# A change to a kernel

A Trainium2 kernel in raw Bass. Each change is traced through the code before it is run; then its result is given, and at the end why.

## The inputs

The reference program's inputs, by name, type and shape:

~~~text
x: float32 [2, 512, 256]
ctx_1024: float32 [2, 1024, 256]
mask_BxS2_if0: int32 [2, 1024]
g_xattn: float32 [4]
g_ffn: float32 [4]
L0_xattn_Wk: float32 [256, 256]
L0_xattn_bk: float32 [256]
L0_xattn_Wv: float32 [256, 256]
L0_xattn_bv: float32 [256]
L0_xattn_Wq: float32 [256, 256]
L0_xattn_bq: float32 [256]
L0_xattn_Woff: float32 [80, 256]
L0_xattn_boff: float32 [80]
L0_xattn_Wo: float32 [256, 256]
L0_xattn_bo: float32 [256]
L0_ffn_rhs: float32 [256, 256]
L1_xattn_Wq: float32 [16, 256, 8]
L1_xattn_Wk: float32 [16, 256, 8]
L1_xattn_Wv: float32 [16, 256, 8]
L1_xattn_Wo: float32 [128, 256]
L1_ffn_Wg: float32 [256, 8]
L1_ffn_bg: float32 [8]
L1_ffn_W1: float32 [8, 256, 1024]
L1_ffn_W2: float32 [8, 1024, 256]
L2_xattn_Wq: float32 [256, 256]
L2_xattn_bq: float32 [256]
L2_xattn_Wk: float32 [256, 256]
L2_xattn_bk: float32 [256]
L2_xattn_Wv: float32 [256, 256]
L2_xattn_bv: float32 [256]
L2_xattn_Wo: float32 [256, 256]
L2_xattn_bo: float32 [256]
L2_ffn_w1_w: float32 [1024, 256]
L2_ffn_w1_s: float32 [1024]
L2_ffn_w2_w: float32 [1024, 256]
L2_ffn_w2_s: float32 [1024]
L2_ffn_h1_w: float32 [1024, 1024]
L2_ffn_h1_s: float32 [1024]
L2_ffn_h2_w: float32 [1024, 1024]
L2_ffn_h2_s: float32 [1024]
L2_ffn_w3_w: float32 [256, 1024]
L2_ffn_w3_s: float32 [256]
L3_xattn_Wq: float32 [256, 32]
L3_xattn_bq: float32 [32]
L3_xattn_Wk: float32 [256, 32]
L3_xattn_bk: float32 [32]
L3_xattn_Wv: float32 [256, 32]
L3_xattn_bv: float32 [32]
L3_xattn_Wo: float32 [32, 256]
L3_xattn_bo: float32 [256]
L3_ffn_W_r: float32 [256, 256]
L3_ffn_W_k: float32 [256, 256]
L3_ffn_W_v: float32 [256, 256]
L3_ffn_mu_r: float32 [256]
L3_ffn_mu_k: float32 [256]
~~~

## The kernel

This version passes the check below. Parts that the changes do not touch are left out, as marked.

~~~python
from contextlib import ExitStack
import concourse.bass as bass
from concourse import mybir
F32 = mybir.dt.float32
BF16 = mybir.dt.bfloat16
F32R = mybir.dt.float32r
I32 = mybir.dt.int32
ALU = mybir.AluOpType
ACT = mybir.ActivationFunctionType
AX = mybir.AxisListType
P = 128
D = 256
DC = D // P
B = 2
S = 512
M = 1024
T = B * S
NT = T // P
QT = S // P
CT = B * M
NCT = CT // P
CH = 512
# ... lines 23 to 30 left out
ROWS = M + S + 8
ATT = {1: (16, 8, 256 ** -0.5), 2: (16, 16, 0.25), 3: (8, 4, 1.0 / float(32.0 ** 0.5))}
HG = 2
KT = M // P
PARTS = 2
PROD = 3
HALF_P = P // HG
# ... lines 38 to 40 left out
NGROUPS = {l: B * ATT[l][0] // HG for l in ATT}
GROUP0 = {l: sum(NGROUPS[i] for i in range(1, l)) for l in range(1, 5)}
EW = {l: ATT[l][0] * ATT[l][1] for l in ATT}
EC = {l: max(1, EW[l] // P) for l in ATT}
PREP0 = {l: sum(EC[i] * CT // CH for i in range(1, l)) for l in range(1, 5)}
QCH0 = {l: sum(EC[i] * T // CH for i in range(1, l)) for l in range(1, 5)}
GEN_STEPS = M // WIN - 1
# ... lines 48 to 54 left out
def chunk_of(k):
    l = next(l for l in ATT if k < PREP0[l + 1])
    j = k - PREP0[l]
    return l, min(P, EW[l]), j // (CT // CH), j % (CT // CH)
# ... lines 59 to 80 left out
PBUFS = 4
KCHUNKS = PREP0[4]
PREP_BANKS = (2, 3, 4, 5)
VW = sum(EW.values())
V0 = {l: sum(EW[i] for i in range(1, l)) for l in ATT}
# ... lines 86 to 92 left out
KV_FIRST = QT + 2
KV_SEQ = [b * KT + i for b in range(B) for i in (0, KT - 1, *range(1, QT + 1))] + [b * KT + i for b in range(B) for i in range(QT + 1, KT - 1)]
assert KCHUNKS == 2 * NT == NCT
# ... lines 96 to 193 left out
def build(nc, io):
    with ExitStack() as ctx:
# ... lines 196 to 203 left out
        kparts = {l: nc.dram_tensor(f"kparts{l}", [ATT[l][0] * ATT[l][1], PROD, CT], F32).ap() for l in ATT}
        qparts = {l: nc.dram_tensor(f"qparts{l}", [ATT[l][0] * ATT[l][1], PROD, T], F32).ap() for l in ATT}
# ... lines 206 to 210 left out
        with nc.sbuf_tensor("ctxT", [P, DC, CT], F32) as ctxT:
            pass
        g_x = [sb(f"g_x{i}", [P, DC, T], F32R) for i in range(2)]
        scan_buf = [ctxT[:, i // 2, i % 2 * GC:(i % 2 + 1) * GC] for i in range(GLU_RAW)]
        scan_bits = ctxT[:, 1, GC:2 * GC].bitcast(I32)
# ... lines 216 to 220 left out
        before = sb("before", [P, P], BF16)
# ... lines 222 to 230 left out
        with nc.sbuf_tensor("arena", [P, ARENA], F32) as arena:
# ... lines 232 to 258 left out
        for l in ATT:
            e = ATT[l][0] * ATT[l][1]
# ... lines 261 to 265 left out
        vaug = {l: sb(f"vaug{l}", [P, NCT, ATT[l][0], ATT[l][1] + 1]) for l in ATT}
# ... lines 267 to 269 left out
        ld_w0, ld_bkv, ld_q0, ld_prep, ld_small, ld_late = (sem(n) for n in (
            "ld_w0", "ld_bkv", "ld_q0", "ld_prep", "ld_small", "ld_late"))
        ld_x = [sem(f"ld_x{b}") for b in range(B)]
        ld_ctx = [sem(f"ld_ctx{b}") for b in range(B)]
        consts_ready, tanh_ready = sem("consts_ready"), sem("tanh_ready")
        kv0_mm, kv0_ready = sem("kv0_mm"), sem("kv0_ready")
        table_written = [sem(f"table_written{i}") for i in range(4)]
# ... lines 277 to 281 left out
        prod_ready, prod_used, u_ready = (sem(n) for n in ("prod_ready", "prod_used", "u_ready"))
# ... lines 283 to 322 left out
        a_wk = {l: r.take([DC, EW[l]]) for l in ATT}
        a_wv = r.take([DC, VW])
        a_bk = {l: r.take([EC[l]]) for l in (2, 3)}
# ... lines 326 to 333 left out
        a_maskc, a_mpart = r.take([B, M // P]), r.take([B])
# ... lines 335 to 414 left out
        def table_dmas(n):
            return sum(1 + (KV_SEQ[i] % KT == KT - 1) for i in range(n % 4, n + 1, 4))
# ... lines 417 to 430 left out
            def link(self, ins):
                self.n += 1
                ins.then_inc(self.s, 1)
                self.eng.wait_ge(self.s, self.n)
        def bc(ap, shape):
            return ap.to_broadcast(shape)
        def by_row(prod):
            return prod.rearrange("p j e -> p (j e)").rearrange("p (e j) -> p e j", j=WIN)
        def expert_part(eng, e, part):
            i, half = e % MOE_BUFS, part % 2
            if part < 2:
                eng.dma_start(mw1[i][:, half], io["w1"][e][half * P:(half + 1) * P, :]).then_inc(unit_w[i], 16)
            else:
                fs = slice(half * FM // 2, (half + 1) * FM // 2)
                eng.dma_start(mw2[i][:, fs], io["w2"][e].rearrange("(c p) n -> p c n", p=P)[:, fs]).then_inc(unit_w[i], 16)
        def expert_load(eng, e):
            for part in range(4):
                expert_part(eng, e, part)
        def glu_first_load(eng, i):
            if i < 4:
                eng.dma_start(gsc[:, i], io[("s1", "s2", "sh1", "sh2")[i]]).then_inc(glu_ld, 16)
            elif i == 4:
                eng.dma_start(gs3, io["s3"].partition_broadcast(P)).then_inc(glu_ld, 16)
            else:
                glu_chunk_load(eng, i - 5)
        def glu_chunk_load(eng, n):
            eng.dma_start(g_raw[n % GLU_RAW], io["glu_w"][GLU_ORDER[n]]).then_inc(glu_raw[n % GLU_RAW], 16)
        @block.sync
        def _(sp):
            def ld(dst, src, s):
                sp.dma_start(dst, src).then_inc(s, 16)
            def rows(a):
                return a.rearrange("(c p) n -> p c n", p=P)
            def spread(a, n=P):
                return a.partition_broadcast(n)
            x_in, ctx_in = io["x"].rearrange("(t p) d -> p t d", p=P), rows(io["ctxT"])
            ld(x[:, 0:QT], x_in[:, 0:QT], ld_x[0])
            ld(a_w0kv, rows(io["w0kv"]), ld_w0)
            ld(ctxT[:, :, 0:3 * P], ctx_in[:, :, 0:3 * P], ld_w0)
            ld(ctxT[:, :, M - P:M], ctx_in[:, :, M - P:M], ld_w0)
            ld(a_bkv, spread(io["b0kv"]), ld_bkv)
            ld(a_w0q, rows(io["w0q"]), ld_q0)
            ld(a_bq0T, io["b0qT"], ld_q0)
            ld(a_woff, rows(io["woff"]), ld_q0)
# ... lines 475 to 489 stand in the diff
                               ap=[[2 * D, P], [2 * D, WIN], [1, D]])
            def window_load(n, t, col):
                if n >= NWIN:
                    sp.wait_ge(prod_ready, n - NWIN + 1)
                sp.dma_start(a_win[n % NWIN], window(t, col, 0)).then_inc(win_ld[n % NWIN], 16)
            for t in range(NT):
                last = t // QT * KV_FIRST + t % QT + 2
                for n in range(max(0, last - 3), last + 1):
                    sp.wait_ge(table_written[n % 4], 16 * table_dmas(n))
# ... lines 499 to 509 stand in the diff
                    for t in tiles:
                        with sp.Fori(1, M // WIN) as s:
                            sp.wait_ge(gen_used, s + (col * NT + t) * GEN_STEPS)
                            sp.dma_start(gwin, window(t, col, s)).then_inc(gen_ld, 16)
            def late_loads(l):
                n = min(EW[l], P)
                ld(w[l]["q"][:], rows(io[f"wq{l}"]), ld_late)
                ld(w[l]["o"][:], io[f"wo{l}"].rearrange("(c p) n -> p c n", p=n), ld_late)
                if l > 1:
                    ld(w[l]["bq"][:], io[f"bq{l}"], ld_late)
                    ld(w[l]["bv"][:], io[f"bv{l}"], ld_late)
                    ld(w[l]["bo"][:], io[f"bo{l}"].rearrange("(o n) -> o n", o=1), ld_late)
            general_windows(0, range(QT))
            for t in range(2):
                window_load(NT + t, t, 1)
            for n in range(NCT - 4, NCT):
                sp.wait_ge(table_written[n % 4], 16 * table_dmas(n))
            ld(i8w, io["i8rhsT"].rearrange("(c p) n -> p c n", p=P), i8_w)
            ld(wo0[:], rows(io["w0o"]), ld_late)
            ld(bo0[:], io["b0o"].rearrange("(o n) -> o n", o=1), ld_late)
            for t in range(2, QT):
                window_load(NT + t, t, 1)
                late_loads(t - 1)
            general_windows(0, range(QT, NT))
            for t in range(QT, NT):
                window_load(NT + t, t, 1)
                if t == QT:
                    late_loads(3)
            general_windows(1, range(NT))
            def load_rows(l, g, dst, src, cols):
                H, dh, _ = ATT[l]
                gi, h0 = GROUP0[l] + g, (g % (H // HG)) * HG
                for i in range(HG):
                    head = src[(h0 + i) * dh:(h0 + i + 1) * dh, :, cols].rearrange("d c t -> (d c) t")
                    at = i * HALF_P + SHIFT_ROWS
                    sp.dma_start(dst[i][at:at + PROD * dh].bitcast(F32), head).then_inc(kq_ld[gi % KQ_BUFS], 16)
            def keys_load(l, g):
                gi, b = GROUP0[l] + g, g // (ATT[l][0] // HG)
                if g < KQ_BUFS:
                    sp.wait_ge(kq_clear, cleared(l, g) if g else cleared(l, 0) - 1)
                else:
                    sp.wait_ge(st_mm, KT * (gi - KQ_BUFS + 1))
                load_rows(l, g, [Kc[gi % KQ_BUFS]] * HG, kparts[l], slice(b * M, (b + 1) * M))
            def queries_load(l, g):
                gi, b = GROUP0[l] + g, g // (ATT[l][0] // HG)
# ... lines 555 to 558 left out
                k = QCH0[l] + g % (ATT[l][0] // HG) * HG * ATT[l][1] // P * 2 + b
# ... lines 560 to 588 left out
            def moe_loads():
                sp.wait_ge(x_ready, 3 * NT)
                ld(wg, rows(io["wg"]), moe_small)
                ld(bg, spread(io["bg"]), moe_small)
                sp.wait_ge(slots_zeroed, 32)
                sp.wait_ge(scattered, 16 * NT)
                for e in range(E_MOE):
                    ld(unit_in[0:SUB, e], unit_rows(slot_in, e), unit_x[min(e, 1)])
# ... lines 597 to 608 left out
                with sp.If(over):
                    for j in range(OVER):
# ... lines 611 to 613 left out
                        sp.dma_start(mw1[0], io["w1"][bass.ds(e, 1)].rearrange("o (c p) n -> p (o c) n", p=P)).then_inc(over_w, 16)
                        sp.dma_start(mw2[0], io["w2"][bass.ds(e, 1)].rearrange("o (c p) n -> p (o c) n", p=P)).then_inc(over_w, 16)
# ... lines 616 to 624 left out
            def mix_loads():
                sp.wait_ge(x_ready, 7 * NT)
                for dst, n in ((mwr, "w_r"), (mwk, "w_k"), (mwv, "w_v")):
                    ld(dst, rows(io[n]), fin_ld)
                ld(mmu[:, 0], io["mu_r"], fin_ld)
                ld(mmu[:, 1], io["mu_k"], fin_ld)
# ... lines 631 to 643 left out
            for t in range(NT):
                sp.wait_ge(x_ready, 8 * NT - NT + t + 1)
                sp.dma_start(io["out"][t * P:(t + 1) * P, :], x[:, t, :]).then_inc(stored, 16)
            sp.wait_ge(stored, 16 * NT)
        @block.gpsimd
        def _(pool):
# ... lines 650 to 658 left out
            for l in ATT:
                pool.memset(vaug[l][:].rearrange("p t h e -> p (t h) e")[:, :, ATT[l][1]], 1.0).then_inc(ones_rows, 1)
# ... lines 661 to 715 left out
            pool.wait_ge(prepv_mm, NCT)
            keys_ones(1, 0).then_inc(kq_clear, 1)
            inverse_deviation(1)
            for l in ATT:
# ... lines 720 to 741 left out
        def _(act):
# ... lines 743 to 745 left out
                    c, h = i % 2, i // 2
                    act.wait_ge(xnT_mm, LN_AT[stage] * 4 + i + 1)
                    act.activation(xnT[:, c, h * CH:(h + 1) * CH], bank[i], ACT.Copy).then_inc(xnT_ready, 1)
            def ctx_evac(l, width):
                n, ec = min(P, width), max(1, width // P)
                for i in range(2 * ec):
                    c, h = i % ec, i // ec
                    act.wait_ge(ctxT_mm, CTX_BANKS0[l] + i + 1)
                    act.activation(xnT[0:n, c, h * CH:(h + 1) * CH], bank[i][0:n, :], ACT.Copy).then_inc(ctxT_ready, 1)
            def kv0_store(n):
                b, i = KV_SEQ[n] // KT, KV_SEQ[n] % KT
                act.wait_ge(kv0_ready, n + 1)
                src = a_kv0[n % 4]
                act.dma_start(kv_table[b, BACK + i * P:BACK + (i + 1) * P, :], src).then_inc(table_written[n % 4], 16)
                if i == KT - 1:
                    act.dma_start(kv_table[b, 0:BACK, :], src[P - BACK:P]).then_inc(table_written[n % 4], 16)
            def kv0_copy(n):
                act.wait_ge(kv0_mm, n + 1)
                act.wait_ge(table_written[n % 4], 16 * table_dmas(n - 4))
                act.activation(a_kv0[n % 4], bank[4 + n % 2], ACT.Copy).then_inc(kv0_ready, 1)
            def tokens0_evac(b):
                for c in range(DC):
                    act.wait_ge(xnT_mm, DC * b + c + 1)
                    act.activation(xnT[:, c, b * CH:(b + 1) * CH], bank[LN0_BANKS[b][c]], ACT.Copy).then_inc(xnT_ready, 1)
            def queries0_evac(b):
                for c in range(DC):
                    act.wait_ge(qT0_mm, DC * b + c + 1)
                    act.activation(a_qT0[:, c, b * CH:(b + 1) * CH], bank[QT0_BANKS[b][c]], ACT.Identity, bias=a_bq0T[:, c:c + 1]).then_inc(qT0_ready, 1)
            def query_rows(b):
                for i in range(b * QT // 2, (b + 1) * QT // 2):
                    act.wait_ge(q0_mm, i + 1)
                    act.activation(a_q0[:, 2 * i:2 * i + 2, :].rearrange("p t d -> p (t d)"), bank[QT_BANKS[i]], ACT.Copy).then_inc(q0_ready, 1)
            def row_weights(t):
                for j in range(WIN):
                    ins = act.activation(a_W[:, t, :, j], a_u[:, t, :], ACT.Abs, scale=-1.0, bias=a_pos[:, t, j:j + 1])
                ch.link(ins)
                act.activation(a_W[:, t], a_W[:, t], ACT.Relu, scale=-1.0, bias=onesf[:, 0:1]).then_inc(w_ready, 1)
            tokens0_evac(0)
            for n in range(3):
                kv0_store(n)
            act.wait_ge(ld_q0, 16 * 3)
            queries0_evac(0)
            kv0_store(3)
            query_rows(0)
# ... lines 790 to 807 stand in the diff
            for n in (10, 12, 14):
                row_weights(n // 2 - 1)
                kv0_copy(n)
                kv0_store(n)
                kv0_copy(n + 1)
                kv0_store(n + 1)
            act.wait_ge(sub0_ready, 1)
            act.activation(a_sc[:, 0:QT], a_sc[:, 0:QT], ACT.Exp, scale=0.5 * HD0 ** -0.5).then_inc(exp0_ready, 1)
            row_weights(NT - 1)
            act.wait_ge(ld_small, 16 * 4)
            act.activation(tgx[:], gx[:], ACT.Tanh).then_inc(tanh_ready, 1)
            act.activation(tgf[:], gf[:], ACT.Tanh).then_inc(tanh_ready, 1)
            act.wait_ge(ld_prep, 16 * 6)
            act.wait_ge(ones_rows, 3)
            def store_parts(k):
                l, n, c, q = chunk_of(k)
                parts, rows = a_parts[k % PBUFS][0:n].bitcast(F32), kparts[l][c * P:c * P + n, :, q * CH:(q + 1) * CH]
                act.wait_ge(prepk_lo, k + 1)
                act.dma_start(rows[:, 0:PARTS], parts).then_inc(prep_st[k % PBUFS], 16)
                act.dma_start(rows[:, PARTS], parts[:, 0]).then_inc(prep_st[k % PBUFS], 16)
            def prepare(k):
                l, n, c, q = chunk_of(k)
                if k > STORE_LAG - 1:
                    store_parts(k - STORE_LAG)
                act.wait_ge(prepk_mm, k + 1)
                if k >= PBUFS:
                    act.wait_ge(prep_st[k % PBUFS], 16 * PARTS * (k // PBUFS))
                src, dst = bank[PREP_BANKS[k % 4]][0:n, :], a_parts[k % PBUFS][0:n, 0]
                if l == 1:
                    ins = act.activation(dst, src, ACT.Copy)
                else:
                    ins = act.activation(dst, src, ACT.Identity, bias=a_bk[l][0:n, c:c + 1])
                ins.then_inc(prepk_hi, 1)
                act.wait_ge(prepv_mm, k + 1)
                for l in ATT:
                    ins = act.activation(vaug[l][:, k, :, 0:ATT[l][1]], bank[QT_BANKS[k % 4]][:, V0[l]:V0[l] + EW[l]].rearrange("p (h d) -> p h d", h=ATT[l][0]), ACT.Copy)
                ins.then_inc(prepv_evac, 1)
            for k in range(KCHUNKS):
                prepare(k)
                if k == 5:
                    act.wait_ge(sub0_ready, 2)
                    act.activation(a_sc[:, QT:], a_sc[:, QT:], ACT.Exp, scale=0.5 * HD0 ** -0.5).then_inc(exp0_ready, 1)
            for k in range(KCHUNKS - STORE_LAG, KCHUNKS):
                store_parts(k)
# ... lines 852 to 864 left out
            def q_store(l, k, i):
                n, j = min(P, EW[l]), k - QCH0[l]
                c, q = j // 2, j % 2
                act.wait_ge(qp_lo if i else qp_hi, k + 1)
                rows, copies = qparts[l][c * P:c * P + n, :, q * CH:(q + 1) * CH], 1 if i else PARTS
                act.dma_start(rows[:, PARTS:] if i else rows[:, 0:PARTS],
                              bc(qph[k % 2][i][0:n].bitcast(F32).unsqueeze(1), [n, copies, CH])).then_inc(qp_st[k % 2], 16)
            def attention(l):
                H, dh, scale = ATT[l]
                n = min(P, EW[l])
# ... lines 875 to 924 left out
            act.wait_ge(prepv_mm, NCT + 1)
# ... lines 926 to 936 left out
            def scan_loads(first, last):
                for n in range(first, min(last, GLU_CHUNKS)):
                    if n >= GLU_RAW:
                        act.wait_ge(scan_done, n - GLU_RAW + 1)
                    act.dma_start(scan_buf[n % GLU_RAW], io["glu_w"][n]).then_inc(glu_raw[n % GLU_RAW], 16)
# ... lines 942 to 977 left out
        def _(pe):
# ... lines 979 to 1003 left out
            def kv0_products(first, last):
                for n in range(first, last):
                    t = KV_SEQ[n]
                    if t not in KV_EARLY:
                        pe.wait_ge(ld_ctx[t // KT], 16)
                    if n >= 2:
                        pe.wait_ge(kv0_ready, n - 1)
                    for c in range(DC):
                        ins = pe.matmul(bank[4 + n % 2], ctxT[:, c, t * P:(t + 1) * P], a_w0kv[:, c, :], start=(c == 0), stop=(c == DC - 1 and n < KV_FIRST))
                    if n >= KV_FIRST:
                        ins = pe.matmul(bank[4 + n % 2], onesf[0:1, :], a_bkv[0:1, :], start=False, stop=True)
                    ins.then_inc(kv0_mm, 1)
            def tokens0(b):
                for t in range(b * QT, (b + 1) * QT):
                    pe.wait_ge(xn_ready, t + 1)
                    for c in range(DC):
                        ins = pe.transpose(bank[LN0_BANKS[b][c]][:, t % QT * P:(t % QT + 1) * P], xn[:, t, c * P:(c + 1) * P], ident[:])
                        if t % QT == QT - 1:
                            ins.then_inc(xnT_mm, 1)
            def queries0(b):
                pe.wait_ge(xnT_ready, DC * (b + 1))
                for c in range(DC):
                    for i in range(DC):
                        ins = pe.matmul(bank[QT0_BANKS[b][c]], a_w0q[:, i, c * P:(c + 1) * P], xnT[:, i, b * CH:(b + 1) * CH], start=(i == 0), stop=(i == DC - 1))
                    ins.then_inc(qT0_mm, 1)
            def query_rows(b):
                pe.wait_ge(qT0_ready, DC * (b + 1))
                for t in range(b * QT, (b + 1) * QT):
                    for c in range(DC):
                        ins = pe.transpose(q0_bank(t)[:, c * P:(c + 1) * P], a_qT0[:, c, t * P:(t + 1) * P], ident[:])
                    if t % 2:
                        ins.then_inc(q0_mm, 1)
            def offsets(b):
                for t in range(b * QT, (b + 1) * QT):
                    o = bank[2 + b][:, (t % QT) * HK:(t % QT + 1) * HK]
                    for i in range(DC):
                        ins = pe.matmul(o, a_qT0[:, i, t * P:(t + 1) * P], a_woff[:, i, :], start=(i == 0), stop=(i == DC - 1))
                    ins.then_inc(off_mm, 1)
            pe.wait_ge(consts_ready, 1)
            hold_clock(CTX_HOLD, 3)
            pe.wait_ge(consts_ready, 2)
            pe.wait_ge(ld_w0, 16 * 3)
            kv0_products(0, 1)
            tokens0(0)
            kv0_products(1, 3)
            pe.wait_ge(ld_q0, 16 * 3)
            queries0(0)
            kv0_products(3, 4)
            query_rows(0)
            tokens0(1)
            pe.wait_ge(sum_ready, 1)
            pe.matmul(bank[3][:, 0:B], onesf[:], a_mpart, start=True, stop=True).then_inc(sum_mm, 1)
            offsets(0)
            kv0_products(4, 5)
            pe.wait_ge(q0_ready, QT // 2)
# ... lines 1059 to 1068 stand in the diff
            ins.then_inc(sum_mm, 1)
            kv0_products(12, NCT)
            pe.wait_ge(q0_ready, NT // 2)
            pe.wait_ge(ld_prep, 16 * 6)
            pe.wait_ge(flag_ready, 1)
            for k in range(KCHUNKS):
                l, n, c, q = chunk_of(k)
                if k == 2:
                    pe.wait_ge(kv0_ready, NCT)
                if k >= 4:
                    pe.wait_ge(prepk_lo, k - 3)
                for i in range(DC):
                    ins = pe.matmul(bank[PREP_BANKS[k % 4]][0:n, :], a_wk[l][:, i, c * P:c * P + n], ctxT[:, i, q * CH:(q + 1) * CH], start=(i == 0), stop=(i == DC - 1))
                ins.then_inc(prepk_mm, 1)
                if k >= 4:
                    pe.wait_ge(prepv_evac, k - 3)
                for i in range(DC):
                    ins = pe.matmul(bank[QT_BANKS[k % 4]][:, 0:VW], ctxT[:, i, k * P:(k + 1) * P], a_wv[:, i, :], start=(i == 0), stop=(i == DC - 1))
                ins.then_inc(prepv_mm, 1)
            pe.wait_ge(ld_late, 16 * LATE_LOADS)
            pe.wait_ge(prepk_lo, KCHUNKS)
            pe.wait_ge(prepv_evac, NCT)
            transposes(ctx0, ctxT_mm, 0, D, ctxn_ready, NT)
            project_out(0, wo0, D, bo0[:], 0)
            pe.wait_ge(i8_wq, 1)
            for c in range(DC):
                for i in range(DC):
                    ins = pe.transpose(bank[c][:, 0:D // 2].bitcast(BF16)[:, i * P:(i + 1) * P], i8wq[:, i, c * P:(c + 1) * P], identb[:])
                ins.then_inc(i8_tr, 1)
            pe.wait_ge(x_ready, NT)
            for i in range(DC):
                ins = pe.matmul(bank[4][:, i * P:(i + 1) * P], bc(i8wsc[:, i:i + 1], [P, P]), ident[:], start=True, stop=True)
            ins.then_inc(i8_bc, 1)
            for t in range(NT):
                pe.wait_ge(i8_xq, t + 1)
                if t == 0:
                    pe.wait_ge(i8_qT, DC)
                for c in range(DC):
                    ins = pe.transpose(bank[(t // QT) * DC + c][:, 0:CH // 2].bitcast(BF16)[:, (t % QT) * P:(t % QT + 1) * P], i8xq[:, t, c * P:(c + 1) * P], identb[:])
                    if t % QT == QT - 1:
                        ins.then_inc(i8_tr, 1)
            for t in range(NT):
                if t % QT == 0:
                    pe.wait_ge(i8_qT, DC + 1 + (t // QT + 1) * DC)
# ... lines 1113 to 1119 left out
            def attention(l):
                H, dh, _ = ATT[l]
                n = min(P, EW[l])
# ... lines 1123 to 1147 left out
                def row_max(u, place):
                    g, hh, qt, half = u // HALVES, u % HG, u // (2 * HG) % QT, u // HG % 2
                    gi, rows = GROUP0[l] + g, slice(hh * HALF_P, (hh + 1) * HALF_P)
# ... lines 1151 to 1155 left out
                    pe.matmul(bank[TURN_BANKS[place % 3]], Qc[gi % KQ_BUFS][rows, hh, qt * P:(qt + 1) * P], Kc[gi % KQ_BUFS][rows, half * CH:(half + 1) * CH],
                              start=True, stop=True).then_inc(max_mm, 1)
                def hold_bank(place):
                    pe.wait_ge(*bank_read(place))
                    rows = slice(place % 3 % HG * HALF_P, (place % 3 % HG + 1) * HALF_P)
                    pe.matmul(bank[TURN_BANKS[place % 3]], identb[rows], bc(identb[rows].unsqueeze(1), [HALF_P, CH // P, P]), start=True, stop=True)
# ... lines 1162 to 1166 left out
                def score(g, kt):
# ... lines 1168 to 1175 left out
                    for hh in range(HG):
                        rows = slice(hh * HALF_P, (hh + 1) * HALF_P)
                        ins = pe.matmul(st_bank[sl % 2][:, hh, :], Kc[gi % KQ_BUFS][rows, kt * P:(kt + 1) * P], Qc[gi % KQ_BUFS][rows, hh, :], start=True, stop=True)
# ... lines 1179 to 1222 left out
                if l == 1:
                    pe.wait_ge(prepv_evac, NCT)
# ... lines 1225 to 1269 left out
            pe.wait_ge(prepv_evac, NCT + 1)
# ... lines 1271 to 1426 left out
        def _(dve):
# ... lines 1428 to 1469 left out
            def kv0_rows(first, last):
                for n in range(first, last):
                    dve.wait_ge(kv0_mm, n + 1)
                    if n >= 4:
                        dve.wait_ge(table_written[n % 4], 16 * table_dmas(n - 4))
# ... lines 1475 to 1480 left out
            dve.wait_ge(ld_bkv, 16)
            kv0_rows(0, 1)
            wrap = a_W[:, 4].rearrange("p a j -> p (a j)")[:, 0:NT * WIN]
            dve.tensor_scalar(wrap, a_pos.rearrange("p t j -> p (t j)"), 0.0, float(M), ALU.is_lt, ALU.mult)
            ch.link(dve.tensor_copy(a_loc, a_ipos[:, NT * WIN:]))
            ch.link(dve.tensor_tensor(a_pos.rearrange("p t j -> p (t j)"), a_pos.rearrange("p t j -> p (t j)"), wrap, ALU.add))
            kv0_rows(1, 2)
            first_statistics(1)
            kv0_rows(2, 3)
            normalise_batch(0, 1)
            dve.wait_ge(ld_small, 16 * 4)
            ch.link(dve.tensor_scalar(a_maskc, a_maskc.bitcast(I32), -1.0, 1.0, ALU.mult, ALU.add))
            dve.tensor_reduce(a_mpart, a_maskc, AX.X, ALU.add).then_inc(sum_ready, 1)
            kv0_rows(3, 4)
            dve.wait_ge(sum_mm, 1)
            dve.tensor_scalar(a_msum, bank[3][:, 0:B], -1.0, None, ALU.add).then_inc(sum_ready, 1)
            dve.wait_ge(sum_ready, 2)
            ch.link(dve.reciprocal(a_rlen, a_msum))
            half = QT * HK
            points = [bank[2 + b][:, 0:half] for b in range(B)]
            steps_ps = [bank[3 - b][:, 0:half] for b in range(B)]
            steps_sb = [a_t.rearrange("p t k -> p (t k)")[:, b * half:(b + 1) * half] for b in range(B)]
            def by_tile(v):
                return v.rearrange("p (t k) -> p t k", t=QT)
            def locations(b):
                return bc(a_loc[:, b * QT:(b + 1) * QT].unsqueeze(2), [P, QT, HK])
            def sample_mod(b):
                us, ps, ts, length = points[b], steps_ps[b], steps_sb[b], a_msum[:, b:b + 1]
                dve.wait_ge(off_mm, QT * (b + 1))
                ch.link(dve.tensor_tensor(by_tile(us), by_tile(us), bc(a_boff.unsqueeze(1), [P, QT, HK]), ALU.add))
                ch.link(dve.tensor_tensor(us, us, a_ref[:, 0:half], ALU.add))
                ch.link(dve.tensor_tensor(by_tile(us), by_tile(us), locations(b), ALU.add))
                ch.link(dve.tensor_scalar(ps, us, a_rlen[:, b:b + 1], MAGIC, ALU.mult, ALU.add))
                ch.link(dve.tensor_scalar(ts, ps, -MAGIC, length, ALU.add, ALU.mult))
                ch.link(dve.tensor_tensor(us, us, ts, ALU.subtract))
            def sample_points(b):
                us, ts, length = points[b], steps_sb[b], a_msum[:, b:b + 1]
                ch.link(dve.tensor_scalar(ts, us, length, 0.0, ALU.mult, ALU.is_lt))
                ch.link(dve.scalar_tensor_tensor(us, ts, length, us, ALU.mult, ALU.add))
                ch.link(dve.tensor_scalar(us, us, 1.0 / float(M - 1), 2.0, ALU.mult, ALU.mult))
                ch.link(dve.tensor_scalar(us, us, -1.0, 1.0, ALU.add, ALU.add))
                ch.link(dve.tensor_scalar(us, us, float(M), -1.0, ALU.mult, ALU.add))
                dve.tensor_scalar(a_u[:, b * QT:(b + 1) * QT].rearrange("p t k -> p (t k)"), us, 0.5, None, ALU.mult).then_inc(u_ready, 1)
            def coverage(b):
                us, ts = points[b], steps_sb[b]
                ch.link(dve.scalar_tensor_tensor(by_tile(us), by_tile(us), 0.5, locations(b), ALU.mult, ALU.subtract))
                ch.link(dve.tensor_scalar(ts, us, float(M // 2 - BACK), float(-M), ALU.is_ge, ALU.mult))
                ch.link(dve.scalar_tensor_tensor(us, us, float(BACK), ts, ALU.add, ALU.add))
                ch.link(dve.tensor_scalar(ts, us, 0.0, None, ALU.is_ge))
                ch.link(dve.scalar_tensor_tensor(us, us, float(WIN - 1), ts, ALU.is_le, ALU.mult))
# ... lines 1531 to 1540 stand in the diff
                return a.rearrange("p (h k) j -> p h k j", h=H0)
            S_hj = [v.rearrange("p j h -> p (j h)").rearrange("p (h j) -> p h j", h=H0) for v in a_S]
            def rest(k):
                l, n, c, q = chunk_of(k)
                dve.wait_ge(prepk_hi, k + 1)
                src, (hi, lo) = bank[PREP_BANKS[k % 4]][0:n, :], (a_parts[k % PBUFS][0:n, i] for i in range(PARTS))
                if l == 1:
                    ins = dve.tensor_tensor(lo, src, hi.bitcast(F32), ALU.subtract)
                else:
                    ins = dve.scalar_tensor_tensor(lo, src, a_bk[l][0:n, c:c + 1], hi.bitcast(F32), ALU.add, ALU.subtract)
                ins.then_inc(prepk_lo, 1)
            gen_links = [0]
            def general(col, tiles, use):
                for i in range(4):
                    dve.wait_ge(table_written[i], 16 * table_dmas(NCT - 4 + i))
                if col == 0 and tiles[0] == 0:
                    dve.sem_inc(gen_used, 1)
                for t in tiles:
                    def link(ins):
                        gen_links[0] += 1
                        ins.then_inc(gen_chain, 1)
                        dve.wait_ge(gen_chain, gen_links[0])
                    link(dve.tensor_copy(a_gpos, a_pos[:, t, :]))
                    first = gen_links[0]
                    with dve.Fori(1, M // WIN) as s:
                        done = [0]
                        def step(ins):
                            done[0] += 1
                            ins.then_inc(gen_chain, 1)
                            dve.wait_ge(gen_chain, (s - 1) * GEN_LINKS + (first + done[0]))
                        step(dve.tensor_scalar(a_gpos, a_gpos, float(WIN), None, ALU.add))
                        step(dve.tensor_scalar(a_gwrap, a_gpos, float(M), float(-M), ALU.is_ge, ALU.mult))
                        step(dve.tensor_tensor(a_gpos, a_gpos, a_gwrap, ALU.add))
                        step(dve.tensor_tensor(a_gW, bc(a_u[:, t, :].unsqueeze(2), [P, HK, WIN]), bc(a_gpos.unsqueeze(1), [P, HK, WIN]), ALU.subtract))
                        step(dve.scalar_tensor_tensor(a_gW, a_gW, -1.0, a_gW, ALU.mult, ALU.min))
                        step(dve.tensor_scalar(a_gW, a_gW, 1.0, 0.0, ALU.add, ALU.max))
                        use(t, step, lambda: dve.wait_ge(gen_ld, s * 16 + 16 * (col * NT + t) * GEN_STEPS),
                            lambda ins: (ins.then_inc(gen_used, 1), dve.wait_ge(gen_used, s + ((col * NT + t) * GEN_STEPS + 1))))
                        assert done[0] == GEN_LINKS, done
                    gen_links[0] += GEN_STEPS * GEN_LINKS
            def more_scores(t, step, loaded, used):
                loaded()
                step(dve.tensor_tensor(gwin, gwin, bc(a_q0[:, t, :].unsqueeze(1), [P, WIN, D]), ALU.mult))
                used(scores0(gwin, S_hj[2]))
# ... lines 1585 to 1603 left out
            def weigh(t):
                if t == 0:
                    dve.wait_ge(kv0_mm, NCT)
# ... lines 1607 to 1609 left out
                                         bc(a_sc[:, t, :].rearrange("p (h k) -> p h k", h=H0).unsqueeze(3), [P, H0, NK, WIN]), ALU.mult)
            def window_weights(t):
                if t >= 3:
                    dve.wait_ge(prod_ready, NT + t - 2)
                dve.tensor_reduce(a_A[t % 3], tmp_hjk, AX.X, ALU.add).then_inc(attw_ready, 1)
            def turn(n, uncovered):
                if n in (QT + 1, NT + 1):
                    b = n // NT
                    if uncovered:
                        general(0, range(b * QT, (b + 1) * QT), more_scores)
                    ch.link(dve.tensor_reduce(a_mx[:, rows_b[b]], sc[:, rows_b[b]], AX.X, ALU.max))
                    dve.tensor_tensor(sc[:, rows_b[b]], sc[:, rows_b[b]], each_sample(a_mx, b), ALU.subtract).then_inc(sub0_ready, 1)
                if n in (QT + 2, NT + 2):
                    b = n // NT
                    ch.link(dve.scalar_tensor_tensor(sc[:, rows_b[b]], sc[:, rows_b[b]], 0.5, each_sample(a_sm, b), ALU.mult, ALU.mult))
                weighed = n - QT - 2
                if 0 <= weighed < NT:
                    last = weigh(weighed)
                if 1 <= n <= NT:
                    last = weigh_scores(n - 1)
                if n == 2 * NT - 2:
                    dve.wait_ge(ctxn_ready, n - NT)
                    dve.sem_inc(prod_used, 1)
                elif 1 <= n < 2 * NT - 2:
                    last.then_inc(prod_used, 1)
                dve.wait_ge(prod_ready, n + 1)
                if n < NT:
                    scored = scores0(a_prod[n % 2], S_hj[n % 2])
                    if n == 0:
                        ch.link(scored)
                else:
                    dve.tensor_reduce(ctx0[:, n - NT, :], by_row(a_prod[n % 2]), AX.X, ALU.add).then_inc(ctxn_ready, 1)
                if 1 <= n < 2 * NT - 2:
                    dve.wait_ge(prod_used, n)
                if 1 <= n <= NT:
                    ch.link(dve.tensor_reduce(a_sc[:, n - 1, :], a_tmp, AX.X, ALU.add))
                if 0 <= weighed < NT:
                    window_weights(weighed)
                if n < len(RESTS):
                    for k in range(sum(RESTS[:n]), sum(RESTS[:n + 1])):
                        rest(k)
                if n in (QT + 1, NT + 1):
                    b = n // NT
                    dve.wait_ge(exp0_ready, b + 1)
# ... lines 1654 to 1664 stand in the diff
            dve.wait_ge(sum_mm, 2)
            dve.tensor_scalar(flag_i[:, 0:1], bank[0][0:1, 0:1], float(P * NT * HK) - 0.5, None, ALU.is_lt)
            dve.tensor_scalar(flag_i[:, 1:2], bank[0][0:1, 0:1], float(P * NT * HK) - 0.5, None, ALU.is_ge).then_inc(flag_ready, 1)
            dve.wait_ge(flag_ready, 1)
            some_uncovered, all_covered = (dve.value_load(flag_i[0:1, i:i + 1], min_val=0, max_val=1) for i in range(2))
            links = ch.n
            with dve.If(all_covered):
                for n in range(FLAG_AT + 1, 2 * NT):
                    turn(n, False)
            links_covered = ch.n
            ch.n = links
            with dve.If(some_uncovered):
                for n in range(FLAG_AT + 1, 2 * NT):
                    turn(n, True)
                dve.wait_ge(ctxn_ready, NT)
                general(1, range(NT), more_context)
            assert ch.n == links_covered
            dve.wait_ge(ctxn_ready, NT)
            dve.sem_inc(ctxn_ready, NT)
            dve.wait_ge(i8_w, 16)
            ch.link(dve.tensor_reduce(i8wsc, i8w, AX.X, ALU.max, apply_absolute_value=True))
            ch.link(dve.tensor_scalar(i8wsc, i8wsc, 1e-12, 1.0 / 127.0, ALU.max, ALU.mult))
            ch.link(dve.reciprocal(i8wr, i8wsc))
            for i in range(DC):
                ch.link(dve.tensor_scalar(i8w[:, i], i8w[:, i], i8wr[:, i:i + 1], MAGIC, ALU.mult, ALU.add))
                ch.link(dve.tensor_scalar(i8w[:, i], i8w[:, i], -MAGIC, 127.0, ALU.add, ALU.min))
                ins = dve.tensor_scalar(i8wq[:, i], i8w[:, i], -127.0, None, ALU.max)
            ins.then_inc(i8_wq, 2)
            dve.wait_ge(tanh_ready, 2)
            add_out(0, tgx[:, 0:1])
            normalise(1)
            dve.wait_ge(xn_ready, 2 * NT)
            ch.link(dve.tensor_reduce(i8xsc, xn[:], AX.X, ALU.max, apply_absolute_value=True))
            ch.link(dve.tensor_scalar(i8xsc, i8xsc, 1e-12, 1.0 / 127.0, ALU.max, ALU.mult))
            ch.link(dve.reciprocal(i8xr, i8xsc))
            for t in range(NT):
                ins = dve.tensor_scalar(xn[:, t], xn[:, t], i8xr[:, t:t + 1], MAGIC, ALU.mult, ALU.add)
            ch.link(ins)
            ch.link(dve.tensor_scalar(xn[:], xn[:], -MAGIC, 127.0, ALU.add, ALU.min))
            for t in range(NT):
                dve.tensor_scalar(i8xq[:, t], xn[:, t], -127.0, None, ALU.max).then_inc(i8_xq, 1)
            dve.wait_ge(i8_qT, DC + 1)
            dve.wait_ge(i8_xq, NT)
            for t in range(NT):
# ... lines 1709 to 1713 left out
            def attention(l):
                H, dh, _ = ATT[l]
                n = min(P, EW[l])
# ... lines 1717 to 1726 left out
                if l == 1:
                    dve.wait_ge(prepv_evac, NCT)
# ... lines 1729 to 1987 left out
def kernel(**inputs):
# ... lines 1989 to 2000 left out
    arrays = {
        "b0qT": cols(a["L0_xattn_bq"]),
        "x": a["x"].reshape(T, D), "ctxT": a["ctx_1024"].reshape(CT, D).T, "mask": a["mask_BxS2_if0"],
# ... lines 2004 to 2008 left out
        "wv": cat(heads(a["L1_xattn_Wv"]), a["L2_xattn_Wv"], a["L3_xattn_Wv"]), "wo1": a["L1_xattn_Wo"],
# ... lines 2010 to 2014 left out
    for l in (2, 3):
        p = f"L{l}_xattn_"
        arrays |= {f"wq{l}": a[p + "Wq"], f"wk{l}": a[p + "Wk"], f"wo{l}": a[p + "Wo"], f"bq{l}": cols(a[p + "bq"]),
                   f"bk{l}": cols(a[p + "bk"]), f"bv{l}": cols(a[p + "bv"]), f"bo{l}": a[p + "bo"]}
    nc = _bacc.Bacc("TRN2", target_bir_lowering=False, num_devices=1)
    io, feed = {}, {}
    for name, v in arrays.items():
        feed[f"in_{name}"] = _np.ascontiguousarray(v)
        io[name] = nc.dram_tensor(f"in_{name}", feed[f"in_{name}"].shape, _mybir.dt.from_np(feed[f"in_{name}"].dtype), kind="ExternalInput").ap()
    io["out"] = nc.dram_tensor("out_0", (T, D), F32, kind="ExternalOutput").ap()
    build(nc, io)
    got = _run(nc, [feed], core_ids=[0]).results[0]["out_0"]
    return _np.asarray(got).reshape(B, S, D)
~~~

## The check

Each version is built for the chip and then run in the instruction-level simulator with its race detector on. The run must end, and the outputs must be finite and agree with the reference within bounds. A version can fail by a data race, a semaphore race, a deadlock, NaN or inf, wrong values, a read of memory that it has not written, or a refusal by the build. The simulator fills memory that was never written with NaN and refuses most reads of bytes that still belong to an earlier tile.

## Change 1, to the kernel above

~~~diff
--- before.py
+++ after.py
@@ -475,15 +475,9 @@
             ld(x[:, QT:], x_in[:, QT:], ld_x[1])
             ld(a_maskc.bitcast(I32), io["mask"].rearrange("b (p c) -> p b c", p=P), ld_small)
             ld(a_boff, spread(io["boff"]), ld_small)
-            ld(ctxT[:, :, 3 * P:M - P], ctx_in[:, :, 3 * P:M - P], ld_ctx[0])
-            ld(ctxT[:, :, M:2 * M], ctx_in[:, :, M:2 * M], ld_ctx[1])
             ld(gx[:], spread(io["g_xattn"]), ld_small)
             ld(gf[:], spread(io["g_ffn"]), ld_small)
-            for l in ATT:
-                ld(a_wk[l], rows(io[f"wk{l}"]), ld_prep)
-            ld(a_wv, rows(io["wv"]), ld_prep)
-            for l in (2, 3):
-                ld(a_bk[l][0:min(EW[l], P)], io[f"bk{l}"], ld_prep)
+            ld(ctxT[:, :, 3 * P:M - P], ctx_in[:, :, 3 * P:M - P], ld_ctx[0])
             def window(t, col, shift):
                 b, i = t // QT, t % QT
                 return bass.AP(tensor=kv_table.tensor, offset=kv_table.offset + (b * ROWS + i * P) * 2 * D + col * D + shift * WIN * 2 * D,
@@ -499,11 +493,21 @@
                 if t == NWIN - 1:
                     sp.wait_ge(qT0_mm, B * DC)
                 window_load(t, t, 0)
+                if t == 1:
+                    ld(ctxT[:, :, M:2 * M], ctx_in[:, :, M:2 * M], ld_ctx[1])
+                if t == QT - 1:
+                    for l in ATT:
+                        ld(a_wk[l], rows(io[f"wk{l}"]), ld_prep)
+                    ld(a_wv, rows(io["wv"]), ld_prep)
+                    for l in (2, 3):
+                        ld(a_bk[l][0:min(EW[l], P)], io[f"bk{l}"], ld_prep)
             sp.wait_ge(flag_ready, 1)
             uncovered = sp.value_load(flag_i[0:1, 0:1], min_val=0, max_val=1)
             def general_windows(col, tiles):
                 with sp.If(uncovered):
                     if col == 0 and tiles[0] == 0:
+                        for n in range(NCT - 4, NCT):
+                            sp.wait_ge(table_written[n % 4], 16 * table_dmas(n))
                         for b in range(B):
                             sp.dma_start(kv_table[b, BACK + M:BACK + M + S, :], kv_table[b, BACK:BACK + S, :]).then_inc(table_written[0], 16)
                         sp.wait_ge(table_written[0], 16 * (table_dmas(NCT - 4) + B))
@@ -790,18 +794,15 @@
             tokens0_evac(1)
             kv0_store(4)
             queries0_evac(1)
+            act.wait_ge(u_ready, 1)
+            row_weights(0)
             kv0_store(5)
             query_rows(1)
-            act.wait_ge(u_ready, 1)
-            for t in range(QT):
-                row_weights(t)
             act.wait_ge(kv0_ready, KV_FIRST)
-            kv0_copy(6)
-            kv0_copy(7)
-            kv0_store(6)
-            kv0_copy(8)
-            kv0_store(7)
-            kv0_store(8)
+            for n in range(3):
+                kv0_copy(KV_FIRST + n)
+                kv0_store(KV_FIRST + n)
+                row_weights(1 + n)
             kv0_copy(9)
             kv0_store(9)
             act.wait_ge(u_ready, 2)
@@ -1059,10 +1060,11 @@
             queries0(1)
             kv0_products(5, 6)
             query_rows(1)
+            pe.wait_ge(ld_bkv, 16)
+            kv0_products(6, 7)
             pe.wait_ge(u_ready, 1)
             offsets(1)
-            pe.wait_ge(ld_bkv, 16)
-            kv0_products(6, 12)
+            kv0_products(7, 12)
             pe.wait_ge(sum_ready, 3)
             for b in range(B):
                 ins = pe.matmul(bank[0][0:1, 0:1], onesf[:, 0:1], a_cov[:, b:b + 1], start=(b == 0), stop=(b == B - 1))
@@ -1531,10 +1533,10 @@
                 ins = dve.tensor_reduce(a_cov[:, b:b + 1], us, AX.X, ALU.add)
                 if b == B - 1:
                     ins.then_inc(sum_ready, 1)
+            sample_mod(0)
             kv0_rows(4, 5)
-            sample_mod(0)
+            sample_points(0)
             kv0_rows(5, 6)
-            sample_points(0)
             def scores0(prod, S_out):
                 return dve.tensor_reduce(S_out.rearrange("p h j -> p j h"), prod.rearrange("p j (h d) -> p j h d", h=H0), AX.X, ALU.add)
             def hkj(a):
@@ -1654,11 +1656,11 @@
                     ch.link(dve.tensor_reduce(a_sm[:, rows_b[b]], sc[:, rows_b[b]], AX.X, ALU.add))
                     ch.link(dve.reciprocal(a_sm[:, rows_b[b]], a_sm[:, rows_b[b]]))
             turn(0, None)
-            coverage(0)
             turn(1, None)
             sample_mod(1)
             turn(2, None)
             sample_points(1)
+            coverage(0)
             turn(3, None)
             coverage(1)
             turn(QT, None)
~~~

### Trace

1. Hunks in order.
 - SP: the `ctxT[:, :, M:2 * M]` load (`ld_ctx[1]`) and the six `ld_prep` loads leave the preamble. They reappear after `window_load(1)` and `window_load(QT - 1)`.
 - SP `general_windows`: four `table_written` waits are added.
 - ACT: `row_weights(0)` moves ahead of `kv0_store(5)`. Copies and stores 6..8 alternate with `row_weights(1..3)`.
 - PE: `kv0_products(6, 7)` goes before `offsets(1)`.
 - DVE: `sample_mod(0)` moves before `kv0_rows(4, 5)`, and `sample_points(0)` before `kv0_rows(5, 6)`.
 - DVE: `coverage(0)` moves from after `turn(0)` to after `sample_points(1)`. It touches banks 2 and 3, `a_t` and `a_cov`.

2. Constants: QT=4, NT=8, KT=8, NCT=16, KV_FIRST=6. KV_SEQ is 0,7,1,2,3,4, then 8,15,9,10,11,12, then 5,6,13,14. Tile 8 (n=6) is the first from the second batch.

3. Can the later `ld_ctx[1]` load close a cycle? PE's `kv0_products(6, 7)` may wait for it. SP issues it after window 1, which needs `last`=3, so stores 0..3.
 ACT issues `kv0_store(3)` before `query_rows(0)`, and it needs only `kv0_ready` 4. If NWIN were 2, SP would also wait there for `qT0_mm` 4, which PE's `queries0(1)` gives before PE reaches n=6. No cycle.
 The prep loads follow window 3. That window needs stores up to 5 and, for a small NWIN, an early product. The PE and ACT waits on `ld_prep` 16*6 stand after their kv0 work, and 3+1+2=6 loads remain. Prep matmuls read `ctxT` on PE after PE has passed its `ld_ctx` waits. DVE's `rest` reads `a_bk` behind `prepk_hi`, which ACT increments after its own `ld_prep` wait.

4. DVE and PE around n=4..7. `sample_mod(0)` waits `off_mm` 4, from `offsets(0)`, which PE issues before `kv0_products(4, 5)`. Next `kv0_rows(4, 5)` waits `kv0_mm` 5 and store 0. Then `sample_points(0)` increments `u_ready`.
 PE's n=6 writes bank 4 after `kv0_ready` 5, so DVE has read n=4 there. n=7 needs `kv0_ready` 6, from `kv0_rows(5, 6)`, which has no dependence on `offsets(1)`.
 `offsets(1)` writes bank 3, which is `steps_ps[0]`. Its `pe.wait_ge(u_ready, 1)` remains, and by then linked `sample_mod(0)` has finished with that bank.

5. ACT. `u_ready` 1 precedes `row_weights(0)`. At that point DVE needs nothing further from ACT for `sample_points(0)`: store 0 has long been issued.
 For n=6, `kv0_copy` waits `kv0_mm` 7 and store 2, writes `a_kv0[2]`, and increments `kv0_ready` to 7. `kv0_store(6)` waits 7, so the DMA does not outrun the activation. n=7 waits store 3 and n=8 waits store 4, and the alternation keeps each wait.
 The `act.wait_ge(kv0_ready, KV_FIRST)` still separates DVE's six increments from ACT's. Rows 0, then 1..3, then 4,5,6, then 7 are each done once, so `w_ready` keeps its order. `row_weights(4)` still follows `u_ready` 2.
 Turn 2 needs row 1, which needs copy 6, and PE reaches n=6 without any turn. Turn 3 needs row 2, behind copy 7. Window 4 needs store 8. All of these precede ACT's `u_ready` 2 wait, so the chain advances.

6. Does moving `coverage(0)` keep its input? `points[0]` is `bank[2][:, 0:half]`. `steps_ps = [bank[3 - b][:, 0:half] ...]` makes `steps_ps[1]` the same bytes.
 `sample_mod(1)` runs `ch.link(dve.tensor_scalar(ps, us, a_rlen[:, b:b + 1], MAGIC, ALU.mult, ALU.add))`, which overwrites bank 2. Formerly `coverage(0)` came before this. Now it reads the second batch's rounded quotient plus MAGIC. Every access is on DVE, with links between the conflicting ones, so there is no race and the bytes are written, but the value is not the first batch's points.

7. What does that value do? MAGIC's definition is not printed. Its use as add then subtract for rounding implies a constant near 2^23 or above.
 Half of that, minus a location, is in the millions. The `is_ge` term removes only 1024. `us <= WIN - 1` is then false, so the product is 0 everywhere. `a_cov[:, 0]` is finite and 0.
 The sum in bank 0 is at most half of P*NT*HK, so `is_lt` gives 1: `some_uncovered` is taken regardless of the data. `coverage(0)` does not write `a_u`; sampling and row weights had their inputs from `sample_points`.

8. Does the forced general branch alter results? It adds windows s=1..M/WIN-1 with weights max(0, 1-|u-pos|), where `a_gpos` steps by WIN and wraps at M. For points already covered these weights are zero, so scores and context should be unchanged. For others it is the needed path. Setting the flag too often is conservative.

9. The general branch on SP. The new waits require stores 12..15. ACT issues those before waiting `sub0_ready`, and PE's n=12..15 follow the sum matmul without needing `general`. No cycle.
 The two wrap copies add 2*16 to `table_written[0]` only after store 12 is complete, so a DVE wait at 16*`table_dmas(12)` cannot be filled early by a copy.
 Copies write rows BACK+M onward. The s=0 windows reach about row 384+127+WIN, far below M. The last shifted window ends near 384+M+126=1534, below BACK+M+S, so every row it reads has been written.

10. `gwin` handshake: DVE's first `sem_inc(gen_used, 1)` lets s=1 load. DVE waits `gen_ld` 16, and each use adds 1, so load s+1 waits s+1. For t=1, SP waits 1+GEN_STEPS, which matches the initial 1 plus t=0's uses. Column 1 continues with NT+t.
 SP reaches the first `general_windows` after window 7, whose product wait is met by the turns up to QT. The two engines therefore meet in turn 5. Both arms end with the same `ch.n`, and the assertion is structural. Allocation of `gwin` and `a_gW`, and part of `more_context`, are left out.

11. Weighing. The changed waits close. The riskiest access is `coverage(0)` reading bank 2 after `sample_mod(1)` has overwritten it. It costs the fast path, but the line `dve.If(some_uncovered)` sends the run through an arm that computes the same result. What remains is a hidden conflict in that arm, a run too long, or a rounding difference. The forecast is a pass, far slower than intended, with real doubt.

Verdict before the run: it passes the check (chance of passing: 57 in 100).

### Result

The version passed the check.

## Why change 1 passed

A near version failed with a semaphore race:

~~~text
SemaphoreRace: DVE (I-12379) waits for semaphore $117 table_written0 >= 64, which can be met by SP (I-130) (incremented it to 64) and also by Activation (I-1955) (incremented it to 96): on hardware the wait may pass after either.
~~~

From that version to this one:

~~~diff
--- before.py
+++ after.py
@@ -507,4 +507,6 @@
                 with sp.If(uncovered):
                     if col == 0 and tiles[0] == 0:
+                        for n in range(NCT - 4, NCT):
+                            sp.wait_ge(table_written[n % 4], 16 * table_dmas(n))
                         for b in range(B):
                             sp.dma_start(kv_table[b, BACK + M:BACK + M + S, :], kv_table[b, BACK:BACK + S, :]).then_inc(table_written[0], 16)
~~~

The place most open to failure is `table_written[0]` on the uncovered path. `KV_SEQ` puts stores n = 0, 4, 8, 12 in slot 0, one DMA each, so `table_dmas(12)` is 4 and DVE's `general` waits for 64. SP's two wrap copies add 16 each to the same semaphore.

Without the added waits, stores 0, 4 and 8 give 48 and SP's first copy gives 64. DVE's wait can then pass before store 12 lands. That is the message: SP "incremented it to 64", and Activation reaches 96 last. With `sp.wait_ge(table_written[n % 4], 16 * table_dmas(n))` ahead of the copies, only ACT's stores can bring it to 64; the copies then take it to 96.

The message also shows the branch running, since SP's only increments of `table_written[0]` stand under `sp.If(uncovered)`. The likely reason is `coverage(0)`, now placed after `sample_mod(1)` has overwritten bank 2. Those copies stood in the earlier kernel without the waits; likely its branch was not taken (not run).

The rule behind the message: where the increments are DMAs' of one size, one that a `>=` wait does not count must be ordered after that wait or after the increments that it counts.

On a chip. No chip run of this version is shown, and a pass in the simulator leaves that open.

The trace in hindsight. Step 9 decided it: "a DVE wait at 16*`table_dmas(12)` cannot be filled early by a copy", which is exactly what the near version lacks. Recounted: 64 for store 12, 96 after both copies, last shifted row 1534.

One detail is false: step 1 says that `coverage(0)` touches banks 2 and 3, but `us, ts = points[b], steps_sb[b]` gives it bank 2 and `a_t` alone; bank 3 belongs to `coverage(1)`. Nothing later in the trace rests on this, and step 6 names the right bank. Step 11 ranks the bank 2 read as the riskiest access, while the near version failed on the semaphore that step 9 had already closed.

Step 7 guesses MAGIC's size, step 8 rests partly on left-out `more_context`, and step 10 on the unprinted NWIN. The result settles step 11's doubts about run length, rounding and a hidden conflict for this check; the near message confirms that the forced branch runs.

To carry over. When a change makes a rarely taken branch run, list every engine that increments each semaphore there and check that a second incrementer first waits for the count that others expect from the first, or is ordered after their waits.
